# A change to a kernel

A Trainium2 kernel in raw Bass. Each change is traced through the code before it is run; then its result is given, and at the end why.

## The kernel

This version passes the check below. Parts that the changes do not touch are left out, as marked.

~~~python
import concourse.bass as bass
from concourse import mybir
from contextlib import ExitStack
BATCH, L, D, S, E = 8, 512, 128, 128, 256
NE, F, TOPK = 8, 512, 2
P = 128
T = L // P
NT = BATCH * T
ROWS = BATCH * L
REGION = ROWS + P
SLOTS = NE * REGION + P
NSLOT = 16
FIRST, OLD = 5, 6
NA = FIRST * L * TOPK // P - (NE - 1)
NB1 = (OLD * L * TOPK - NA * P + NE * (P - 1)) // P
NBLK = ROWS * TOPK // P + NE - 1
NB = NBLK - NA
RW = D + 2
NOWHERE = ROWS * TOPK + 808
EPS = 1e-5
POOL0, ROPE, SOFT, TOP, POS = 22, 3, 7, 3, 6
TABA, TAIL_AT, TABB = 16, 2, 21
HALF = S // 2
PARTS = ((0, 0), (0, 1), (1, 0))
XN_AT, ROUTER_AT, EXP_AT, PREFIX_AT, COUNT_AT = 3, 5, 7, 8, 10
SCATTER_AT, TAILS_AT, ADD_AT = 11, 29, 61
WROW = F + D + T
def build_layer(nc, x, g, uv_w, gamma, beta, w_rel, o_w, res_scale, ffn_gamma, ffn_beta,
                Wr, br, W1, b1, W2, b2, rope_cos, rope_sin, out):
    f32, f32r, u32, i32 = mybir.dt.float32, mybir.dt.float32r, mybir.dt.uint32, mybir.dt.int32
    ALU = mybir.AluOpType
    ACT = mybir.ActivationFunctionType
    AX = mybir.AxisListType.X
    slots = nc.dram_tensor("slots", [SLOTS, RW], f32).ap()
    y2 = nc.dram_tensor("y2", [ROWS * TOPK, D], f32).ap()
    w_long = nc.dram_tensor("w_long", [1, 2 * L - 1], f32).ap()
    NREL = w_rel.shape[1]
    ctx = ExitStack()
    with ctx:
        def sb(name, shape, dt=f32):
            return ctx.enter_context(nc.sbuf_tensor(name, shape, dt))
        def sem(name):
            return ctx.enter_context(nc.semaphore(name))
        def ps(name, shape):
            return ctx.enter_context(nc.psum_tensor(name, shape, f32))
        B_xT, B_m = ps("B_xT", [P, 512]), ps("B_m", [P, 512])
        B_uv, B_S, B_o = ps("B_uv", [P, 1024]), ps("B_S", [P, 2, 512]), ps("B_o", [P, 1024])
        B_T = (B_xT[:, 0:P], B_S[:, 0, 0:P])
# ... lines 49 to 52 left out
        ones = sb("ones", [P, P])
        before = sb("before", [P, P])
# ... lines 55 to 64 left out
        ow_raw = sb("ow_raw", [P, E])
        uvT = sb("uvT", [P, 2, 5 * P], f32r)
        owT = sb("owT", [P, 2, D])
        G = sb("G", [P, 2, 7 * P], f32r)
        ident_r = sb("ident_r", [P, P], f32r)
        gb = sb("gb", [P, 2, 2])
        g_half = sb("g_half", [P, 2])
        g_col = sb("g_col", [P, 1])
        cosT = sb("cosT", [P, L])
        sinT = sb("sinT", [P, L])
# ... lines 75 to 86 left out
        acc = sb("acc", [P, NT, D])
# ... lines 88 to 100 left out
        res = sb("res", [P, T, D])
        xT = sb("xT", [P, 2, 2, L], f32r)
        th_u = sb("th_u", [P, 1024])
        th_b = sb("th_b", [P, L])
        th_v = sb("th_v", [P, 1024])
        u2 = sb("u2", [P, 2, 1024])
        v2 = sb("v2", [P, 2, T, E])
        base2 = sb("base2", [P, L])
        gbase = sb("gbase", [P, 2, L])
        gswap = sb("gswap", [P, 2, L])
        t1 = sb("t1", [P, 2, L])
        w_row = th_u[0:1, 0:2 * L - 1]
        t2 = sb("t2", [P, 2, L])
        qk = sb("qk", [P, 2, L])
        s_rel = sb("s_rel", [P, 2, L])
        w_skew = s_rel[:, :, :].rearrange("p k l -> p (k l)")[:, 0:7 * P]
        K = sb("K", [P, T, L])
        go = sb("go", [P, 2, L])
        x1 = sb("x1", [P, T, D])
        st2 = sb("st2", [P, T, 6])
        mv2 = sb("mv2", [P, T, 2])
        pw2 = sb("pw2", [P, 2, T])
        rs2 = sb("rs2", [P, 2, T])
        sc2 = sb("sc2", [P, T])
        mr2 = sb("mr2", [P, T])
        rows = sb("rows", [P, 2, TOPK, T, RW])
        xnT = sb("xnT", [P, L])
        lg = sb("lg", [P, T, NE + 8])
        lm = sb("lm", [P, T, NE + TOPK])
        ex = sb("ex", [P, T, NE + TOPK])
        sm = sb("sm", [P, T])
        ri = sb("ri", [P, T])
        i8 = sb("i8", [P, T, 8], u32)
# ... lines 134 to 172 left out
        yb = u2[:, :, :].rearrange("p q l -> p (q l)").rearrange("p (n d) -> p n d", n=NSLOT)
        fin = [x_all[:, b * T * TOPK:(b + 1) * T * TOPK, :].rearrange("p (t k) d -> p t k d", k=TOPK) for b in range(4)]
        fin += [w.rearrange("p k l -> p (k l)").rearrange("p (t k d) -> p t k d", t=T, k=TOPK)
                for w in (gbase[:, :, :], gswap[:, :, :])]
        fin += [v2[:, q, :, :].rearrange("p t (k d) -> p t k d", k=TOPK) for q in range(2)]
        s_dve0, s_act0 = sem("setup_dve_step"), sem("table_loaded")
        s_ld_uvw, s_ld_b1, s_ld_small, s_ld_skew = sem("uvw_loaded"), sem("b1_loaded"), sem("small_loaded"), sem("skew_loaded")
        s_w_row, s_ld_rope, s_ld_rep, s_ld_w1 = sem("bias_row_filled"), sem("rope_loaded"), sem("rep_loaded"), sem("w1_loaded")
        s_ld_w2, s_ld_b2 = sem("w2_loaded"), sem("b2_loaded")
        s_ld_affine = sem("ffn_affine_loaded")
        s_pool0 = sem("pool_constants")
        s_wT_ps, s_wT = sem("weights_transposed_psum"), sem("weights_transposed")
        s_gh = sem("g_half_ready")
        s_b1_ps, s_b1 = sem("b1T_ps"), sem("b1T_step")
        s_c_ps, s_c_rows, s_d_ps, s_d = sem("c_rows_ps"), sem("c_rows_ready"), sem("d_ps"), sem("d_ready")
        x_loaded = sem("x_loaded")
        ln1_step, ln1_var, ln1_rstd = sem("ln1_step"), sem("ln1_var"), sem("ln1_rstd")
        mr1_ready, rg_ready, xs_ready, z_ready, res_step = sem("mr1_ready"), sem("rg_ready"), sem("xs_ready"), sem("z_ready"), sem("res_step")
        xT_ps, xT_ready, xT_split = sem("xT_ps"), sem("xT_ready"), sem("xT_split")
        proj_ps, tanh_done, silu_done = sem("proj_ps"), sem("tanh_done"), sem("silu_done")
        scaled, rope_step = sem("base_scaled"), sem("rope_step")
        s_ps, k_step = sem("scores_ps"), sem("k_step")
        av_ps, gated, ow_ps, x1_ready = sem("av_ps"), sem("gated"), sem("ow_ps"), sem("x1_ready")
        ln2_step, ln2_var, ln2_rstd = sem("ln2_step"), sem("ln2_var"), sem("ln2_rstd")
        sc2_ready, xs2_ready, acc_ready = sem("sc2_ready"), sem("xs2_ready"), sem("acc_ready")
        xn_copied = sem("xn_copied")
        xnT_ps, xnT_ready, logit_ps = sem("xnT_ps"), sem("xnT_ready"), sem("logit_ps")
        soft_step, exp_done = sem("softmax_step"), sem("exp_done")
        top_step, prefix_ps, pos_step = sem("top_step"), sem("prefix_ps"), sem("pos_step")
        scattered = (sem("scattered_even"), sem("scattered_odd"))
# ... lines 203 to 219 left out
        def after(eng, s, value):
            if not isinstance(value, int) or value > 0:
                eng.wait_ge(s, value)
        def tok(b):
            return bass.ds(b * T, T)
        def apart(eng):
            eng.sem_inc(takes_wait[eng.engine], 1)
        def pipeline(eng):
            def at(t):
                return [b if 0 <= b < BATCH else None for b in (t + 2, t + 1, t, t - 1)] + [t]
            for t in range(-2, BATCH):
                yield at(t)
        def loads_of(n):
            return 16 * (n // NSLOT + 1)
        def puts_below(k, end):
            return 16 * len(range(k, end, NSLOT))
# ... lines 236 to 244 left out
        def _(sp):
            def load_x(b):
                if b > 0:
                    sp.wait_ge(x_loaded, 16 * b)
                sp.dma_start(x_all[:, b * T:(b + 1) * T, :],
                             x[b, :, :].rearrange("(t p) d -> p t d", p=P)).then_inc(x_loaded, 16)
# ... lines 251 to 254 left out
            sp.wait_ge(s_w_row, 1)
            sp.dma_start(w_long, w_row[:, :]).then_inc(s_ld_skew, 16)
            sp.dma_start(cosT[:, :], rope_cos).then_inc(s_ld_rope, 16)
            sp.dma_start(sinT[:, :], rope_sin).then_inc(s_ld_rope, 16)
            sp.wait_ge(s_ld_skew, 32)
            sp.dma_start(w_skew[:, :], bass.AP(tensor=w_long.tensor, offset=0,
                                               ap=[[1, P], [1, 7 * P]])).then_inc(s_ld_skew, 16)
            for rep, vector in ((res_rep, res_scale), (br_rep, br)):
                sp.dma_start(rep[:, :], vector.partition_broadcast(P)).then_inc(s_ld_rep, 16)
            load_x(2)
# ... lines 265 to 267 left out
                load_x(b)
            sp.wait_ge(s_pool0, POOL0)
            sp.dma_start(slots[NE * REGION:SLOTS, :], zrow[:, :]).then_inc(dump_zeroed, 16)
            def load_block(n):
                k = n % NSLOT
                row = sp.value_load(row_tab[0:1, n:n + 1], min_val=0, max_val=SLOTS - P)
                sp.dma_start(xb[:, k, :], slots[bass.ds(row, P), :]).then_inc(blk_loaded[k], 16)
# ... lines 275 to 277 left out
            for n in range(NBLK):
                if n >= NSLOT:
                    sp.wait_ge(y_ready, n - NSLOT + 1)
                    sp.wait_ge(blk_stored[n % NSLOT], 16 * (n // NSLOT))
                if n == TAILS_AT:
                    sp.wait_ge(tabB_step, TAIL_AT)
                    zero_tails(sp, range(NE))
                if n == NA:
# ... lines 286 to 312 left out
        def _(pool):
# ... lines 314 to 364 left out
            def scatter_tile(b, q, c):
                if c == 0:
                    pool.wait_ge(pos_step, POS * (b + 1))
                    pool.wait_ge(soft_step, SOFT * (b + 1))
                    pool.wait_ge(xn_copied, b + 1)
                pool.indirect_dma_start(
                    out=slots, out_offset=bass.IndirectOffsetOnAxis(ap=pos[:, q % 2, c:c + 1], axis=0),
                    in_=rows[:, q % 2, c // T, c % T, :], in_offset=None).then_inc(scattered[b % 2], 16)
# ... lines 373 to 405 left out
        def _(act):
            act.dma_start(w_row[:, 0:NREL], w_rel).then_inc(s_ld_skew, 16)
            act.dma_start(ow_raw[:, :], o_w).then_inc(s_ld_uvw, 16)
            with nc.allow_non_contiguous_dma(reason="512 words, once"):
                for n, w in enumerate((gamma, beta)):
                    act.dma_start(gb[:, n, :], w.rearrange("k s -> s k")).then_inc(s_ld_small, 16)
                act.dma_start(g_col[:, :], g.partition_broadcast(P)).then_inc(s_ld_small, 16)
# ... lines 413 to 416 left out
            act.dma_start(W2s[:, :].rearrange("p (e c d) -> p e c d", e=NE, c=T),
                          W2.rearrange("e (c p) d -> p e c d", p=P)).then_inc(s_ld_w2, 16)
            act.wait_ge(s_pool0, POOL0)
            nc.scalar.activation(xnT[:, 0:1], ones[:, 0:1], ACT.Tanh).then_inc(s_act0, 1)
            def evac_xT(b, q):
                act.wait_ge(xT_ps, b + 1)
                after(act, proj_ps, 3 * b - 3)
                nc.scalar.activation(xT[:, q % 2, 0, :], B_xT[:, :], ACT.Copy).then_inc(xT_ready, 1)
            def tanh(b, n):
                th, ps = ((th_b, B_xT), (th_u, B_uv), (th_v, B_uv))[n]
                act.wait_ge(proj_ps, 3 * b + n + 1)
                after(act, silu_done, 3 * b + n - 2)
                nc.scalar.activation(th[:, :], ps[:, :], ACT.Tanh, scale=0.5).then_inc(tanh_done, 1)
            def evac_xnT(b):
                act.wait_ge(xnT_ps, b + 1)
                after(act, logit_ps, b)
                after(act, s_ld_affine, 0 if b else 32)
                nc.scalar.activation(xnT[:, :], B_m[:, :], ACT.Identity, bias=fb_col[:, :],
                                     scale=fg_col[:, :]).then_inc(xnT_ready, 1)
            def exps(b):
                act.wait_ge(soft_step, SOFT * b + 3)
                nc.scalar.activation(ex[:, :, :], lm[:, :, :], ACT.Exp).then_inc(exp_done, 1)
            def tile_affine(outs, ins, scale, bias):
                for t in range(T):
                    last = nc.scalar.activation(outs(t), ins(t), ACT.Identity, bias=bias[:, t:t + 1],
                                                scale=scale[:, t:t + 1])
                return last
# ... lines 444 to 449 left out
            def first_norm(b, q):
                act.wait_ge(mr1_ready, b + 1)
                after(act, res_step, 2 * b - 2)
                apart(act)
                tile_affine(lambda t: z[:, q % 2, t, :], lambda t: x_all[:, bass.ds(b * T + t, 1), :].rearrange("p a d -> p (a d)"),
                            rs1[:, 0, :], mr1).then_inc(z_ready, 1)
            def squares(b, j):
                act.wait_ge(s_ps, 4 * b + j + 1)
                after(act, k_step, 8 * b + 2 * j - 2)
                nc.scalar.activation(s_rel[:, j % 2, :], B_S[:, j % 2, :], ACT.Relu).then_inc(k_step, 1)
                if j == 0:
                    after(act, av_ps, b)
                act.wait_ge(k_step, 8 * b + 2 * j + 1)
                nc.scalar.activation(K[:, j, :], s_rel[:, j % 2, :], ACT.Square).then_inc(k_step, 1)
            def scale_base(b):
                act.wait_ge(s_gh, 1)
                act.wait_ge(silu_done, 3 * b + 1)
                after(act, rope_step, ROPE * b - 1)
                for k in range(2):
                    nc.scalar.activation(gbase[:, k, :], base2[:, :], ACT.Identity, bias=gb[:, 1, k:k + 1],
                                         scale=g_half[:, k:k + 1]).then_inc(scaled, 1)
            def swap_base(b, lo, hi):
                act.wait_ge(scaled, 4 * b + 2)
                nc.scalar.activation(gswap[lo:lo + HALF, :, :], gbase[hi:hi + HALF, :, :], ACT.Copy).then_inc(scaled, 1)
            def residual_of_ffn(b):
                act.wait_ge(sc2_ready, b + 1)
                tile_affine(lambda t: acc[:, bass.ds(b * T + t, 1), :].rearrange("p a d -> p (a d)"),
                            lambda t: x1[:, t, :], sc2, mr2).then_inc(acc_ready, 1)
            def evac_d(h):
                act.wait_ge(s_d_ps, h + 1)
                nc.scalar.activation(d_b1[:, 4 * h:4 * h + 4, 0:D], B_m[:, :].rearrange("p (e d) -> p e d", d=D),
                                     ACT.Copy).then_inc(s_d, 1)
            def copy_rows(b, q):
                act.wait_ge(xs2_ready, b + 1)
                nc.scalar.activation(rows[:, q % 2, 1, :, 0:D], rows[:, q % 2, 0, :, 0:D], ACT.Copy).then_inc(xn_copied, 1)
            def weights_of(n):
                if n == 0:
                    act.wait_ge(tabA_step, TABA)
# ... lines 488 to 494 left out
            def block_input(n):
                act.wait_ge(xbT_ps, n + 1)
                after(act, h_ps, n - 1)
                nc.scalar.activation(xbT[:, n % 2, :], B_T[n % 2], ACT.Identity, bias=fb_col[:, :],
                                     scale=fg_col[:, :]).then_inc(xbT_ready, 1)
# ... lines 500 to 502 left out
                                     scale=xb[:, n % NSLOT, D + 1:D + 2]).then_inc(y_ready, 1)
            for n, p, a, r, q in pipeline(act):
                if p is not None:
                    tanh(p, 0)
                if a is not None:
                    squares(a, 0)
                    squares(a, 1)
                if p is not None:
                    scale_base(p)
                if a is not None:
                    squares(a, 2)
                    squares(a, 3)
                if p is not None and a is None:
                    act.wait_ge(s_ld_skew, 32)
                if p is not None:
                    tanh(p, 1)
                    swap_base(p, 0, HALF)
                    swap_base(p, HALF, 0)
                if a == 0:
                    evac_d(0)
                    evac_d(1)
                if r is not None:
                    evac_xnT(r)
                if n is not None:
                    scaled_x(n)
                if r is not None:
                    residual_of_ffn(r)
                if a == BATCH - 1:
                    weights_of(0)
                if n is not None:
                    evac_xT(n, q)
                if r is not None:
                    exps(r)
                    copy_rows(r, q + 1)
                if p is not None:
                    tanh(p, 2)
                if n is not None:
                    first_norm(n, q)
            block_input(0)
            weights_of(1)
            block_input(1)
            for n in range(NBLK + 2):
# ... lines 545 to 549 left out
                    block_input(n + 2)
                if n == XN_AT:
                    evac_xnT(BATCH - 1)
                    residual_of_ffn(BATCH - 1)
                if n == EXP_AT:
                    exps(BATCH - 1)
                    copy_rows(BATCH - 1, BATCH - 1)
            for k in range(NSLOT):
                act.wait_ge(blk_stored[k], puts_below(k, NBLK))
            for h in range(2):
# ... lines 560 to 566 left out
        def _(te):
# ... lines 568 to 577 left out
            te.wait_ge(s_wT, 2)
            def bias_window():
                te.wait_ge(s_ld_skew, 48)
                for s in range(7):
                    d = 6 - s
                    last = nc.tensor.matmul(B_o[:, s * P:(s + 1) * P], w_skew[:, d * P:(d + 1) * P], flip[:, :],
                                            start=True, stop=True)
                last.then_inc(s_wT_ps, 1)
# ... lines 586 to 631 left out
            def scores(b):
                te.wait_ge(rope_step, ROPE * (b + 1))
                for j in range(T):
                    if not isinstance(b, int) or 4 * b + j >= 2:
                        te.wait_ge(k_step, 8 * b + 2 * j - 3)
                    nc.tensor.matmul(B_S[:, j % 2, :], qk[:, 1, j * P:(j + 1) * P], qk[:, 0, :],
                                     start=True, stop=False)
                    for part in range(2):
                        last = nc.tensor.matmul(B_S[:, j % 2, :], ident_r[:, :], G[:, part, (3 - j) * P:(3 - j) * P + L],
                                                start=False, stop=(part == 1))
                    last.then_inc(s_ps, 1)
            def attend(b, q, tiles):
                if 0 in tiles:
# ... lines 645 to 783 left out
        def _(dve):
            def chain(s, total, b):
                count = [0]
                def link(ins, wait=True):
                    count[0] += 1
                    assert count[0] <= total
                    ins.then_inc(s, 1)
                    if wait:
                        dve.wait_ge(s, total * b + count[0])
                return link
# ... lines 794 to 797 left out
            cp(before_r[:, :], before[:, :])
            ts(selcum[:, :], ones[:, 0:NE], 0.0, None, ALU.mult).then_inc(s_dve0, 1)
            dve.wait_ge(s_ld_skew, 16)
            cp(w_row[:, NREL:], w_row[:, NREL - 1:NREL].broadcast_to([1, 2 * L - 1 - NREL])).then_inc(s_w_row, 1)
            def small_weights():
                dve.wait_ge(s_ld_small, 16 * 4)
                ts(g_half[:, :], gb[:, 0, :], 0.5, None, ALU.mult).then_inc(s_gh, 1)
            def weights():
                dve.wait_ge(s_wT_ps, 1)
                cp(uvT[:, 0, :], B_uv[:, 0:640]).then_inc(s_wT, 1)
# ... lines 808 to 821 left out
            def bias_window():
                dve.wait_ge(s_wT_ps, 2)
                cp(ident_r[:, :], ident[:, :])
                cp(G[:, 0, :], B_o[:, 0:7 * P]).then_inc(s_wT, 1)
                dve.wait_ge(s_wT, 3)
                tt(G[:, 1, :], B_o[:, 0:7 * P], G[:, 0, :].bitcast(f32), ALU.subtract).then_inc(s_wT, 1)
            def ln1_stats(b):
                link = chain(ln1_step, 3, b)
                dve.wait_ge(x_loaded, 16 * b + 16)
# ... lines 831 to 848 left out
            def xT_rest(b, q):
                dve.wait_ge(xT_ready, b + 1)
                tt(xT[:, q % 2, 1, :], B_xT[:, :], xT[:, q % 2, 0, :].bitcast(f32), ALU.subtract).then_inc(xT_split, 1)
            def silu(b, n, q):
                dve.wait_ge(tanh_done, 3 * b + n + 1)
                if n == 0:
                    after(dve, scaled, 4 * b)
                if n == 1:
                    after(dve, gated, b - 1)
                if n == 2:
                    after(dve, av_ps, b - 1)
                o, th, ps = ((base2[:, :], th_b, B_xT), (u2[:, q % 2, :], th_u, B_uv),
                             (v2[:, q % 2, :, :].rearrange("p t e -> p (t e)"), th_v, B_uv))[n]
                stt(o, th[:, :], 1.0, ps[:, :], ALU.add, ALU.mult).then_inc(silu_done, 1)
            both = [P, 2, L]
            def rope_cos(b):
                dve.wait_ge(s_ld_rope, 32)
                dve.wait_ge(scaled, 4 * b + 2)
                after(dve, rope_step, ROPE * b)
                tt(t1[:, :, :], gbase[:, :, :], cosT[:, :].unsqueeze(1).broadcast_to(both),
                   ALU.mult).then_inc(rope_step, 1)
            def rope_sin(b):
                after(dve, rope_step, ROPE * b)
                dve.wait_ge(scaled, 4 * b + 4)
                tt(t2[:, :, :], gswap[:, :, :], sinT[:, :].unsqueeze(1).broadcast_to(both),
                   ALU.mult).then_inc(rope_step, 1)
            def rope_sum(b):
                dve.wait_ge(rope_step, ROPE * b + 2)
                after(dve, s_ps, 4 * b)
                tt(qk[:, :, :], t1[:, :, :], t2[:, :, :], ALU.add).then_inc(rope_step, 1)
            def gate(b, q):
                dve.wait_ge(av_ps, b + 1)
                after(dve, ow_ps, b)
                tt(go[:, :, :], B_o[:, :].rearrange("p (c l) -> p c l", c=2),
                   u2[:, q % 2, :].rearrange("p (c l) -> p c l", c=2), ALU.mult).then_inc(gated, 1)
            def ln2_stats(b):
                link = chain(ln2_step, 2, b)
                dve.wait_ge(ow_ps, b + 1)
                dve.wait_ge(res_step, 2 * b + 2)
                after(dve, acc_ready, b)
                stt(x1[:, :, :], B_o[:, 0:T * D].rearrange("p (t d) -> p t d", t=T), 1.0 / (4 * S), res[:, :, :],
                    ALU.mult, ALU.add).then_inc(x1_ready, 1)
                dve.wait_ge(x1_ready, b + 1)
                for t in range(T):
                    last = nc.vector.bn_stats(st2[:, t, :], x1[:, t, :])
                link(last)
                apart(dve)
                for t in range(T):
# ... lines 897 to 899 left out
                ts(pw2[:, 1, :], mv2[:, :, 1], 1.0 + EPS, EPS * EPS, ALU.mult, ALU.add).then_inc(ln2_var, 1)
            def ln2_apply(b, q):
                dve.wait_ge(ln2_rstd, b + 1)
                ts(sc2[:, :], rs2[:, 0, :], 1.0, None, ALU.add)
                stt(mr2[:, :], mv2[:, :, 0], -1.0, rs2[:, 0, :], ALU.mult, ALU.mult).then_inc(sc2_ready, 1)
                after(dve, scattered[b % 2], 16 * TOPK * T * (b // 2))
                for t in range(T):
                    last = ts(rows[:, q % 2, 0, t, 0:D], x1[:, t, :], mv2[:, t, 0:1], rs2[:, 1, t:t + 1],
                              ALU.subtract, ALU.mult)
                last.then_inc(xs2_ready, 1)
            def logits(b):
# ... lines 911 to 922 left out
                return link
            def softmax(b, q, link):
                dve.wait_ge(exp_done, b + 1)
                link(red(sm[:, :], ex[:, :, 0:NE], AX, ALU.add))
                link(nc.vector.reciprocal(ri[:, :], sm[:, :]))
                link(tt(rows[:, q % 2, :, :, D + 1:D + 2].rearrange("p k t a -> p t (k a)"), ex[:, :, NE:NE + TOPK],
                        ri[:, :].unsqueeze(2).broadcast_to([P, T, TOPK]), ALU.mult), wait=False)
# ... lines 930 to 981 left out
                def link(ins):
                    count[0] += 1
                    ins.then_inc(seg_known, 1)
                    dve.wait_ge(seg_known, count[0])
# ... lines 986 to 1050 left out
            def add_choice(i):
                b, k = i // TOPK, i % TOPK
                a = acc[:, b * T:(b + 1) * T, :]
                if i == 0:
                    dve.wait_ge(acc_ready, BATCH)
                if k == 0:
                    dve.wait_ge(fin_loaded[b], 16)
                else:
# ... lines 1059 to 1061 left out
            dve.wait_ge(s_pool0, POOL0)
            first_table, rest = table_a(), segments()
            for n, p, a, r, q in pipeline(dve):
                if p is not None:
                    silu(p, 0, q + 1)
                if n is not None:
                    ln1_stats(n)
                if n is not None and p is None:
                    small_weights()
                if r is not None:
                    ln2_apply(r, q + 1)
                if a == BATCH - 2:
# ... lines 1074 to 1079 left out
                    next(rest)
                if p is not None:
                    rope_cos(p)
                if p is not None and a is None:
                    silu(p, 1, q + 1)
                if n is not None:
                    ln1_apply(n)
                if n is not None and p is None:
                    weights()
                if p is not None and a is not None:
                    silu(p, 1, q + 1)
                if p is not None:
                    rope_sin(p)
                if p is not None and a is None:
# ... lines 1094 to 1108 left out
                    top(r)
                if a == BATCH - 1:
                    hidden_relu(0)
                if r is not None:
                    softmax(r, q + 1, link)
                if n is not None or a == BATCH - 2:
                    if a is not None:
                        gate(a, q)
                if p is not None:
                    silu(p, 2, q + 1)
                if a is not None:
                    ln2_stats(a)
                if r is not None:
                    positions(r, q + 1)
            table = table_b()
            for n in range(NBLK + 2):
# ... lines 1125 to 1152 left out
_INS = ["L0_attn_x", "L0_attn_g", "L0_attn_uv_w", "L0_attn_gamma", "L0_attn_beta", "L0_attn_w_rel",
# ... lines 1154 to 1161 left out
def kernel(**inputs):
# ... lines 1163 to 1169 left out
    args = [nc.dram_tensor(name, a.shape, mybir.dt.from_np(a.dtype), kind="ExternalInput").ap()
            for name, a in arrays.items()]
    out = nc.dram_tensor("out", (BATCH, L, D), mybir.dt.float32, kind="ExternalOutput").ap()
# ... lines 1173 to 1176 left out
~~~

## The check

Each version is built for the chip and then run in the instruction-level simulator with its race detector on. The run must end, and the outputs must be finite and agree with the reference within bounds. A version can fail by a data race, a semaphore race, a deadlock, NaN or inf, wrong values, a read of memory that it has not written, or a refusal by the build. The simulator fills memory that was never written with NaN and refuses most reads of bytes that still belong to an earlier tile. The race detector takes semaphore waits and drains, with what follows from them, as order. Queue order serves between TensorE's matmuls and transposes, except in the row-tile case below; on another engine it does not order a compute instruction's write after an earlier compute instruction's read, whatever the distance. It also counts as data races, when nothing orders them, two engines on one PSUM bank and 32-partition quadrant, reads included; two matmuls from different row tiles of one tiling mode into one bank and quadrant; and two Pool instructions in which different Q7 cores both read or both write the same 16 partitions, the cores being counted from each operand's start partition. A wait on an engine's compute instruction covers its earlier compute instructions. Most reads of SBUF or PSUM bytes last written under another tensor's name are refused, padding included.

## Change 1, to the kernel above

~~~diff
--- before.py
+++ after.py
@@ -18,12 +18,12 @@
 RW = D + 2
 NOWHERE = ROWS * TOPK + 808
 EPS = 1e-5
-POOL0, ROPE, SOFT, TOP, POS = 22, 3, 7, 3, 6
+POOL0, ROPE, SOFT, TOP, POS = 22, 4, 10, 3, 6
 TABA, TAIL_AT, TABB = 16, 2, 21
 HALF = S // 2
 PARTS = ((0, 0), (0, 1), (1, 0))
 XN_AT, ROUTER_AT, EXP_AT, PREFIX_AT, COUNT_AT = 3, 5, 7, 8, 10
-SCATTER_AT, TAILS_AT, ADD_AT = 11, 29, 61
+SCATTER_AT, TAILS_AT, ADD_AT, RES_AT = 11, 29, 61, 4
 WROW = F + D + T
 def build_layer(nc, x, g, uv_w, gamma, beta, w_rel, o_w, res_scale, ffn_gamma, ffn_beta,
                 Wr, br, W1, b1, W2, b2, rope_cos, rope_sin, out):
@@ -33,7 +33,7 @@
     AX = mybir.AxisListType.X
     slots = nc.dram_tensor("slots", [SLOTS, RW], f32).ap()
     y2 = nc.dram_tensor("y2", [ROWS * TOPK, D], f32).ap()
-    w_long = nc.dram_tensor("w_long", [1, 2 * L - 1], f32).ap()
+    w_long = nc.dram_tensor("w_long", [1, 3 * P], f32).ap()
     NREL = w_rel.shape[1]
     ctx = ExitStack()
     with ctx:
@@ -65,10 +65,10 @@
         ow_raw = sb("ow_raw", [P, E])
         uvT = sb("uvT", [P, 2, 5 * P], f32r)
         owT = sb("owT", [P, 2, D])
-        G = sb("G", [P, 2, 7 * P], f32r)
+        G = sb("G", [P, 2, 2 * P], f32r)
+        w_last = sb("w_last", [P, 1])
         ident_r = sb("ident_r", [P, P], f32r)
         gb = sb("gb", [P, 2, 2])
-        g_half = sb("g_half", [P, 2])
         g_col = sb("g_col", [P, 1])
         cosT = sb("cosT", [P, L])
         sinT = sb("sinT", [P, L])
@@ -101,32 +101,31 @@
         res = sb("res", [P, T, D])
         xT = sb("xT", [P, 2, 2, L], f32r)
         th_u = sb("th_u", [P, 1024])
-        th_b = sb("th_b", [P, L])
         th_v = sb("th_v", [P, 1024])
         u2 = sb("u2", [P, 2, 1024])
         v2 = sb("v2", [P, 2, T, E])
         base2 = sb("base2", [P, L])
         gbase = sb("gbase", [P, 2, L])
-        gswap = sb("gswap", [P, 2, L])
         t1 = sb("t1", [P, 2, L])
-        w_row = th_u[0:1, 0:2 * L - 1]
+        w_row = th_u[0:1, 0:3 * P]
         t2 = sb("t2", [P, 2, L])
         qk = sb("qk", [P, 2, L])
         s_rel = sb("s_rel", [P, 2, L])
-        w_skew = s_rel[:, :, :].rearrange("p k l -> p (k l)")[:, 0:7 * P]
+        w_skew = s_rel[:, :, :].rearrange("p k l -> p (k l)")[:, 0:2 * P]
         K = sb("K", [P, T, L])
         go = sb("go", [P, 2, L])
-        x1 = sb("x1", [P, T, D])
         st2 = sb("st2", [P, T, 6])
         mv2 = sb("mv2", [P, T, 2])
         pw2 = sb("pw2", [P, 2, T])
         rs2 = sb("rs2", [P, 2, T])
-        sc2 = sb("sc2", [P, T])
-        mr2 = sb("mr2", [P, T])
+        sc2 = sb("sc2", [P, NT])
+        mr2 = sb("mr2", [P, NT])
         rows = sb("rows", [P, 2, TOPK, T, RW])
         xnT = sb("xnT", [P, L])
         lg = sb("lg", [P, T, NE + 8])
         lm = sb("lm", [P, T, NE + TOPK])
+        th = sb("th", [P, T, NE + TOPK])
+        em = sb("em", [P, T, NE + TOPK])
         ex = sb("ex", [P, T, NE + TOPK])
         sm = sb("sm", [P, T])
         ri = sb("ri", [P, T])
@@ -173,23 +172,22 @@
         yb = u2[:, :, :].rearrange("p q l -> p (q l)").rearrange("p (n d) -> p n d", n=NSLOT)
         fin = [x_all[:, b * T * TOPK:(b + 1) * T * TOPK, :].rearrange("p (t k) d -> p t k d", k=TOPK) for b in range(4)]
         fin += [w.rearrange("p k l -> p (k l)").rearrange("p (t k d) -> p t k d", t=T, k=TOPK)
-                for w in (gbase[:, :, :], gswap[:, :, :])]
+                for w in (gbase[:, :, :], th_v[:, :].rearrange("p (k l) -> p k l", k=2))]
         fin += [v2[:, q, :, :].rearrange("p t (k d) -> p t k d", k=TOPK) for q in range(2)]
         s_dve0, s_act0 = sem("setup_dve_step"), sem("table_loaded")
         s_ld_uvw, s_ld_b1, s_ld_small, s_ld_skew = sem("uvw_loaded"), sem("b1_loaded"), sem("small_loaded"), sem("skew_loaded")
         s_w_row, s_ld_rope, s_ld_rep, s_ld_w1 = sem("bias_row_filled"), sem("rope_loaded"), sem("rep_loaded"), sem("w1_loaded")
         s_ld_w2, s_ld_b2 = sem("w2_loaded"), sem("b2_loaded")
-        s_ld_affine = sem("ffn_affine_loaded")
+        s_ld_affine, s_ld_last = sem("ffn_affine_loaded"), sem("last_bias_loaded")
         s_pool0 = sem("pool_constants")
         s_wT_ps, s_wT = sem("weights_transposed_psum"), sem("weights_transposed")
-        s_gh = sem("g_half_ready")
         s_b1_ps, s_b1 = sem("b1T_ps"), sem("b1T_step")
         s_c_ps, s_c_rows, s_d_ps, s_d = sem("c_rows_ps"), sem("c_rows_ready"), sem("d_ps"), sem("d_ready")
         x_loaded = sem("x_loaded")
         ln1_step, ln1_var, ln1_rstd = sem("ln1_step"), sem("ln1_var"), sem("ln1_rstd")
         mr1_ready, rg_ready, xs_ready, z_ready, res_step = sem("mr1_ready"), sem("rg_ready"), sem("xs_ready"), sem("z_ready"), sem("res_step")
         xT_ps, xT_ready, xT_split = sem("xT_ps"), sem("xT_ready"), sem("xT_split")
-        proj_ps, tanh_done, silu_done = sem("proj_ps"), sem("tanh_done"), sem("silu_done")
+        proj_ps, silu_done = sem("proj_ps"), sem("silu_done")
         scaled, rope_step = sem("base_scaled"), sem("rope_step")
         s_ps, k_step = sem("scores_ps"), sem("k_step")
         av_ps, gated, ow_ps, x1_ready = sem("av_ps"), sem("gated"), sem("ow_ps"), sem("x1_ready")
@@ -255,10 +253,11 @@
             sp.wait_ge(s_w_row, 1)
             sp.dma_start(w_long, w_row[:, :]).then_inc(s_ld_skew, 16)
             sp.dma_start(cosT[:, :], rope_cos).then_inc(s_ld_rope, 16)
-            sp.dma_start(sinT[:, :], rope_sin).then_inc(s_ld_rope, 16)
+            for lo, hi in ((0, HALF), (HALF, 0)):
+                sp.dma_start(sinT[lo:lo + HALF, :], rope_sin[hi:hi + HALF, :]).then_inc(s_ld_rope, 16)
             sp.wait_ge(s_ld_skew, 32)
             sp.dma_start(w_skew[:, :], bass.AP(tensor=w_long.tensor, offset=0,
-                                               ap=[[1, P], [1, 7 * P]])).then_inc(s_ld_skew, 16)
+                                               ap=[[1, P], [1, 2 * P]])).then_inc(s_ld_skew, 16)
             for rep, vector in ((res_rep, res_scale), (br_rep, br)):
                 sp.dma_start(rep[:, :], vector.partition_broadcast(P)).then_inc(s_ld_rep, 16)
             load_x(2)
@@ -268,6 +267,12 @@
                 load_x(b)
             sp.wait_ge(s_pool0, POOL0)
             sp.dma_start(slots[NE * REGION:SLOTS, :], zrow[:, :]).then_inc(dump_zeroed, 16)
+            def copy_rows(b):
+                sp.wait_ge(xs2_ready, b + 1)
+                after(sp, scattered[b % 2], 16 * TOPK * T * (b // 2))
+                sp.dma_start(rows[:, b % 2, 1, :, 0:D], rows[:, b % 2, 0, :, 0:D]).then_inc(xn_copied, 16)
+            for b in range(BATCH - 1):
+                copy_rows(b)
             def load_block(n):
                 k = n % NSLOT
                 row = sp.value_load(row_tab[0:1, n:n + 1], min_val=0, max_val=SLOTS - P)
@@ -279,6 +284,8 @@
                 if n >= NSLOT:
                     sp.wait_ge(y_ready, n - NSLOT + 1)
                     sp.wait_ge(blk_stored[n % NSLOT], 16 * (n // NSLOT))
+                if n == NSLOT + 2:
+                    copy_rows(BATCH - 1)
                 if n == TAILS_AT:
                     sp.wait_ge(tabB_step, TAIL_AT)
                     zero_tails(sp, range(NE))
@@ -366,7 +373,7 @@
                 if c == 0:
                     pool.wait_ge(pos_step, POS * (b + 1))
                     pool.wait_ge(soft_step, SOFT * (b + 1))
-                    pool.wait_ge(xn_copied, b + 1)
+                    pool.wait_ge(xn_copied, 16 * (b + 1))
                 pool.indirect_dma_start(
                     out=slots, out_offset=bass.IndirectOffsetOnAxis(ap=pos[:, q % 2, c:c + 1], axis=0),
                     in_=rows[:, q % 2, c // T, c % T, :], in_offset=None).then_inc(scattered[b % 2], 16)
@@ -406,6 +413,8 @@
         def _(act):
             act.dma_start(w_row[:, 0:NREL], w_rel).then_inc(s_ld_skew, 16)
             act.dma_start(ow_raw[:, :], o_w).then_inc(s_ld_uvw, 16)
+            with nc.allow_non_contiguous_dma(reason="one word for all partitions, once"):
+                act.dma_start(w_last[:, :], w_rel[0, NREL - 1:NREL].partition_broadcast(P)).then_inc(s_ld_last, 16)
             with nc.allow_non_contiguous_dma(reason="512 words, once"):
                 for n, w in enumerate((gamma, beta)):
                     act.dma_start(gb[:, n, :], w.rearrange("k s -> s k")).then_inc(s_ld_small, 16)
@@ -417,16 +426,22 @@
             act.dma_start(W2s[:, :].rearrange("p (e c d) -> p e c d", e=NE, c=T),
                           W2.rearrange("e (c p) d -> p e c d", p=P)).then_inc(s_ld_w2, 16)
             act.wait_ge(s_pool0, POOL0)
-            nc.scalar.activation(xnT[:, 0:1], ones[:, 0:1], ACT.Tanh).then_inc(s_act0, 1)
+            nc.scalar.activation(xnT[:, 0:1], ones[:, 0:1], ACT.Silu).then_inc(s_act0, 1)
             def evac_xT(b, q):
                 act.wait_ge(xT_ps, b + 1)
                 after(act, proj_ps, 3 * b - 3)
                 nc.scalar.activation(xT[:, q % 2, 0, :], B_xT[:, :], ACT.Copy).then_inc(xT_ready, 1)
-            def tanh(b, n):
-                th, ps = ((th_b, B_xT), (th_u, B_uv), (th_v, B_uv))[n]
+            def silu(b, n, q):
                 act.wait_ge(proj_ps, 3 * b + n + 1)
-                after(act, silu_done, 3 * b + n - 2)
-                nc.scalar.activation(th[:, :], ps[:, :], ACT.Tanh, scale=0.5).then_inc(tanh_done, 1)
+                if n == 0:
+                    after(act, scaled, 2 * b)
+                if n == 1:
+                    after(act, gated, b - 1)
+                if n == 2:
+                    after(act, av_ps, b - 1)
+                o, ps = ((base2[:, :], B_xT), (u2[:, q % 2, :], B_uv),
+                         (v2[:, q % 2, :, :].rearrange("p t e -> p (t e)"), B_uv))[n]
+                nc.scalar.activation(o, ps[:, :], ACT.Silu).then_inc(silu_done, 1)
             def evac_xnT(b):
                 act.wait_ge(xnT_ps, b + 1)
                 after(act, logit_ps, b)
@@ -435,7 +450,7 @@
                                      scale=fg_col[:, :]).then_inc(xnT_ready, 1)
             def exps(b):
                 act.wait_ge(soft_step, SOFT * b + 3)
-                nc.scalar.activation(ex[:, :, :], lm[:, :, :], ACT.Exp).then_inc(exp_done, 1)
+                nc.scalar.activation(th[:, :, :], lm[:, :, :], ACT.Tanh, scale=0.5).then_inc(exp_done, 1)
             def tile_affine(outs, ins, scale, bias):
                 for t in range(T):
                     last = nc.scalar.activation(outs(t), ins(t), ACT.Identity, bias=bias[:, t:t + 1],
@@ -456,32 +471,28 @@
             def squares(b, j):
                 act.wait_ge(s_ps, 4 * b + j + 1)
                 after(act, k_step, 8 * b + 2 * j - 2)
-                nc.scalar.activation(s_rel[:, j % 2, :], B_S[:, j % 2, :], ACT.Relu).then_inc(k_step, 1)
+                after(act, s_ld_last, 0 if b else 16)
+                nc.scalar.activation(s_rel[:, j % 2, :], B_S[:, j % 2, :], ACT.Relu, bias=w_last[:, :]).then_inc(k_step, 1)
                 if j == 0:
                     after(act, av_ps, b)
                 act.wait_ge(k_step, 8 * b + 2 * j + 1)
                 nc.scalar.activation(K[:, j, :], s_rel[:, j % 2, :], ACT.Square).then_inc(k_step, 1)
             def scale_base(b):
-                act.wait_ge(s_gh, 1)
+                after(act, s_ld_small, 0 if b else 16 * 4)
                 act.wait_ge(silu_done, 3 * b + 1)
                 after(act, rope_step, ROPE * b - 1)
                 for k in range(2):
                     nc.scalar.activation(gbase[:, k, :], base2[:, :], ACT.Identity, bias=gb[:, 1, k:k + 1],
-                                         scale=g_half[:, k:k + 1]).then_inc(scaled, 1)
-            def swap_base(b, lo, hi):
-                act.wait_ge(scaled, 4 * b + 2)
-                nc.scalar.activation(gswap[lo:lo + HALF, :, :], gbase[hi:hi + HALF, :, :], ACT.Copy).then_inc(scaled, 1)
-            def residual_of_ffn(b):
-                act.wait_ge(sc2_ready, b + 1)
-                tile_affine(lambda t: acc[:, bass.ds(b * T + t, 1), :].rearrange("p a d -> p (a d)"),
-                            lambda t: x1[:, t, :], sc2, mr2).then_inc(acc_ready, 1)
+                                         scale=gb[:, 0, k:k + 1]).then_inc(scaled, 1)
+            def residual_of_ffn(i):
+                act.wait_ge(sc2_ready, i // T + 1)
+                act.wait_ge(xs2_ready, i // T + 1)
+                nc.scalar.activation(acc[:, i, :], acc[:, i, :], ACT.Identity, bias=mr2[:, i:i + 1],
+                                     scale=sc2[:, i:i + 1]).then_inc(acc_ready, 1)
             def evac_d(h):
                 act.wait_ge(s_d_ps, h + 1)
                 nc.scalar.activation(d_b1[:, 4 * h:4 * h + 4, 0:D], B_m[:, :].rearrange("p (e d) -> p e d", d=D),
                                      ACT.Copy).then_inc(s_d, 1)
-            def copy_rows(b, q):
-                act.wait_ge(xs2_ready, b + 1)
-                nc.scalar.activation(rows[:, q % 2, 1, :, 0:D], rows[:, q % 2, 0, :, 0:D], ACT.Copy).then_inc(xn_copied, 1)
             def weights_of(n):
                 if n == 0:
                     act.wait_ge(tabA_step, TABA)
@@ -503,41 +514,35 @@
                                      scale=xb[:, n % NSLOT, D + 1:D + 2]).then_inc(y_ready, 1)
             for n, p, a, r, q in pipeline(act):
                 if p is not None:
-                    tanh(p, 0)
-                if a is not None:
-                    squares(a, 0)
-                    squares(a, 1)
-                if p is not None:
                     scale_base(p)
                 if a is not None:
-                    squares(a, 2)
-                    squares(a, 3)
+                    for j in range(T):
+                        squares(a, j)
                 if p is not None and a is None:
                     act.wait_ge(s_ld_skew, 32)
                 if p is not None:
-                    tanh(p, 1)
-                    swap_base(p, 0, HALF)
-                    swap_base(p, HALF, 0)
+                    silu(p, 1, q + 1)
                 if a == 0:
                     evac_d(0)
                     evac_d(1)
-                if r is not None:
-                    evac_xnT(r)
                 if n is not None:
                     scaled_x(n)
                 if r is not None:
-                    residual_of_ffn(r)
+                    evac_xnT(r)
+                if n is not None and a is not None:
+                    first_norm(n, q)
                 if a == BATCH - 1:
                     weights_of(0)
                 if n is not None:
                     evac_xT(n, q)
                 if r is not None:
                     exps(r)
-                    copy_rows(r, q + 1)
+                if n is not None and a is None:
+                    first_norm(n, q)
                 if p is not None:
-                    tanh(p, 2)
+                    silu(p, 2, q + 1)
                 if n is not None:
-                    first_norm(n, q)
+                    silu(n, 0, q)
             block_input(0)
             weights_of(1)
             block_input(1)
@@ -550,10 +555,10 @@
                     block_input(n + 2)
                 if n == XN_AT:
                     evac_xnT(BATCH - 1)
-                    residual_of_ffn(BATCH - 1)
+                if RES_AT <= n < RES_AT + NT:
+                    residual_of_ffn(n - RES_AT)
                 if n == EXP_AT:
                     exps(BATCH - 1)
-                    copy_rows(BATCH - 1, BATCH - 1)
             for k in range(NSLOT):
                 act.wait_ge(blk_stored[k], puts_below(k, NBLK))
             for h in range(2):
@@ -578,8 +583,8 @@
             te.wait_ge(s_wT, 2)
             def bias_window():
                 te.wait_ge(s_ld_skew, 48)
-                for s in range(7):
-                    d = 6 - s
+                for s in range(2):
+                    d = 1 - s
                     last = nc.tensor.matmul(B_o[:, s * P:(s + 1) * P], w_skew[:, d * P:(d + 1) * P], flip[:, :],
                                             start=True, stop=True)
                 last.then_inc(s_wT_ps, 1)
@@ -634,11 +639,13 @@
                 for j in range(T):
                     if not isinstance(b, int) or 4 * b + j >= 2:
                         te.wait_ge(k_step, 8 * b + 2 * j - 3)
-                    nc.tensor.matmul(B_S[:, j % 2, :], qk[:, 1, j * P:(j + 1) * P], qk[:, 0, :],
-                                     start=True, stop=False)
-                    for part in range(2):
-                        last = nc.tensor.matmul(B_S[:, j % 2, :], ident_r[:, :], G[:, part, (3 - j) * P:(3 - j) * P + L],
-                                                start=False, stop=(part == 1))
+                    varies = (2 - j) * P
+                    last = nc.tensor.matmul(B_S[:, j % 2, :], qk[:, 1, j * P:(j + 1) * P], qk[:, 0, :],
+                                            start=True, stop=True)
+                    if varies > 0:
+                        for part in range(2):
+                            last = nc.tensor.matmul(B_S[:, j % 2, L - varies:], ident_r[:, :], G[:, part, 0:varies],
+                                                    start=False, stop=(part == 1), skip_group_check=True)
                     last.then_inc(s_ps, 1)
             def attend(b, q, tiles):
                 if 0 in tiles:
@@ -798,10 +805,7 @@
             cp(before_r[:, :], before[:, :])
             ts(selcum[:, :], ones[:, 0:NE], 0.0, None, ALU.mult).then_inc(s_dve0, 1)
             dve.wait_ge(s_ld_skew, 16)
-            cp(w_row[:, NREL:], w_row[:, NREL - 1:NREL].broadcast_to([1, 2 * L - 1 - NREL])).then_inc(s_w_row, 1)
-            def small_weights():
-                dve.wait_ge(s_ld_small, 16 * 4)
-                ts(g_half[:, :], gb[:, 0, :], 0.5, None, ALU.mult).then_inc(s_gh, 1)
+            cp(w_row[:, NREL:], w_row[:, NREL - 1:NREL].broadcast_to([1, 3 * P - NREL])).then_inc(s_w_row, 1)
             def weights():
                 dve.wait_ge(s_wT_ps, 1)
                 cp(uvT[:, 0, :], B_uv[:, 0:640]).then_inc(s_wT, 1)
@@ -822,9 +826,11 @@
             def bias_window():
                 dve.wait_ge(s_wT_ps, 2)
                 cp(ident_r[:, :], ident[:, :])
-                cp(G[:, 0, :], B_o[:, 0:7 * P]).then_inc(s_wT, 1)
+                dve.wait_ge(s_ld_last, 16)
+                ts(G[:, 0, :], B_o[:, 0:2 * P], w_last[:, :], None, ALU.subtract).then_inc(s_wT, 1)
                 dve.wait_ge(s_wT, 3)
-                tt(G[:, 1, :], B_o[:, 0:7 * P], G[:, 0, :].bitcast(f32), ALU.subtract).then_inc(s_wT, 1)
+                stt(G[:, 1, :], B_o[:, 0:2 * P], w_last[:, :], G[:, 0, :].bitcast(f32), ALU.subtract,
+                    ALU.subtract).then_inc(s_wT, 1)
             def ln1_stats(b):
                 link = chain(ln1_step, 3, b)
                 dve.wait_ge(x_loaded, 16 * b + 16)
@@ -849,31 +855,21 @@
             def xT_rest(b, q):
                 dve.wait_ge(xT_ready, b + 1)
                 tt(xT[:, q % 2, 1, :], B_xT[:, :], xT[:, q % 2, 0, :].bitcast(f32), ALU.subtract).then_inc(xT_split, 1)
-            def silu(b, n, q):
-                dve.wait_ge(tanh_done, 3 * b + n + 1)
-                if n == 0:
-                    after(dve, scaled, 4 * b)
-                if n == 1:
-                    after(dve, gated, b - 1)
-                if n == 2:
-                    after(dve, av_ps, b - 1)
-                o, th, ps = ((base2[:, :], th_b, B_xT), (u2[:, q % 2, :], th_u, B_uv),
-                             (v2[:, q % 2, :, :].rearrange("p t e -> p (t e)"), th_v, B_uv))[n]
-                stt(o, th[:, :], 1.0, ps[:, :], ALU.add, ALU.mult).then_inc(silu_done, 1)
             both = [P, 2, L]
             def rope_cos(b):
-                dve.wait_ge(s_ld_rope, 32)
-                dve.wait_ge(scaled, 4 * b + 2)
+                dve.wait_ge(s_ld_rope, 48)
+                dve.wait_ge(scaled, 2 * b + 2)
                 after(dve, rope_step, ROPE * b)
                 tt(t1[:, :, :], gbase[:, :, :], cosT[:, :].unsqueeze(1).broadcast_to(both),
                    ALU.mult).then_inc(rope_step, 1)
             def rope_sin(b):
                 after(dve, rope_step, ROPE * b)
-                dve.wait_ge(scaled, 4 * b + 4)
-                tt(t2[:, :, :], gswap[:, :, :], sinT[:, :].unsqueeze(1).broadcast_to(both),
-                   ALU.mult).then_inc(rope_step, 1)
+                dve.wait_ge(scaled, 2 * b + 2)
+                for lo, hi in ((0, HALF), (HALF, 0)):
+                    tt(t2[lo:lo + HALF, :, :], gbase[hi:hi + HALF, :, :],
+                       sinT[hi:hi + HALF, :].unsqueeze(1).broadcast_to([HALF, 2, L]), ALU.mult).then_inc(rope_step, 1)
             def rope_sum(b):
-                dve.wait_ge(rope_step, ROPE * b + 2)
+                dve.wait_ge(rope_step, ROPE * b + 3)
                 after(dve, s_ps, 4 * b)
                 tt(qk[:, :, :], t1[:, :, :], t2[:, :, :], ALU.add).then_inc(rope_step, 1)
             def gate(b, q):
@@ -885,12 +881,12 @@
                 link = chain(ln2_step, 2, b)
                 dve.wait_ge(ow_ps, b + 1)
                 dve.wait_ge(res_step, 2 * b + 2)
-                after(dve, acc_ready, b)
-                stt(x1[:, :, :], B_o[:, 0:T * D].rearrange("p (t d) -> p t d", t=T), 1.0 / (4 * S), res[:, :, :],
+                x1 = acc[:, tok(b), :]
+                stt(x1, B_o[:, 0:T * D].rearrange("p (t d) -> p t d", t=T), 1.0 / S, res[:, :, :],
                     ALU.mult, ALU.add).then_inc(x1_ready, 1)
                 dve.wait_ge(x1_ready, b + 1)
                 for t in range(T):
-                    last = nc.vector.bn_stats(st2[:, t, :], x1[:, t, :])
+                    last = nc.vector.bn_stats(st2[:, t, :], acc[:, b * T + t, :])
                 link(last)
                 apart(dve)
                 for t in range(T):
@@ -900,11 +896,11 @@
                 ts(pw2[:, 1, :], mv2[:, :, 1], 1.0 + EPS, EPS * EPS, ALU.mult, ALU.add).then_inc(ln2_var, 1)
             def ln2_apply(b, q):
                 dve.wait_ge(ln2_rstd, b + 1)
-                ts(sc2[:, :], rs2[:, 0, :], 1.0, None, ALU.add)
-                stt(mr2[:, :], mv2[:, :, 0], -1.0, rs2[:, 0, :], ALU.mult, ALU.mult).then_inc(sc2_ready, 1)
+                ts(sc2[:, tok(b)], rs2[:, 0, :], 1.0, None, ALU.add)
+                stt(mr2[:, tok(b)], mv2[:, :, 0], -1.0, rs2[:, 0, :], ALU.mult, ALU.mult).then_inc(sc2_ready, 1)
                 after(dve, scattered[b % 2], 16 * TOPK * T * (b // 2))
                 for t in range(T):
-                    last = ts(rows[:, q % 2, 0, t, 0:D], x1[:, t, :], mv2[:, t, 0:1], rs2[:, 1, t:t + 1],
+                    last = ts(rows[:, q % 2, 0, t, 0:D], acc[:, b * T + t, :], mv2[:, t, 0:1], rs2[:, 1, t:t + 1],
                               ALU.subtract, ALU.mult)
                 last.then_inc(xs2_ready, 1)
             def logits(b):
@@ -923,6 +919,9 @@
                 return link
             def softmax(b, q, link):
                 dve.wait_ge(exp_done, b + 1)
+                link(ts(em[:, :, :], th[:, :, :], -1.0, 1.0, ALU.mult, ALU.add))
+                link(nc.vector.reciprocal(em[:, :, :], em[:, :, :]))
+                link(stt(ex[:, :, :], th[:, :, :], 1.0, em[:, :, :], ALU.add, ALU.mult))
                 link(red(sm[:, :], ex[:, :, 0:NE], AX, ALU.add))
                 link(nc.vector.reciprocal(ri[:, :], sm[:, :]))
                 link(tt(rows[:, q % 2, :, :, D + 1:D + 2].rearrange("p k t a -> p t (k a)"), ex[:, :, NE:NE + TOPK],
@@ -1052,7 +1051,7 @@
                 b, k = i // TOPK, i % TOPK
                 a = acc[:, b * T:(b + 1) * T, :]
                 if i == 0:
-                    dve.wait_ge(acc_ready, BATCH)
+                    dve.wait_ge(acc_ready, NT)
                 if k == 0:
                     dve.wait_ge(fin_loaded[b], 16)
                 else:
@@ -1062,12 +1061,10 @@
             dve.wait_ge(s_pool0, POOL0)
             first_table, rest = table_a(), segments()
             for n, p, a, r, q in pipeline(dve):
-                if p is not None:
-                    silu(p, 0, q + 1)
                 if n is not None:
                     ln1_stats(n)
                 if n is not None and p is None:
-                    small_weights()
+                    dve.wait_ge(s_ld_small, 16 * 4)
                 if r is not None:
                     ln2_apply(r, q + 1)
                 if a == BATCH - 2:
@@ -1080,14 +1077,10 @@
                     next(rest)
                 if p is not None:
                     rope_cos(p)
-                if p is not None and a is None:
-                    silu(p, 1, q + 1)
                 if n is not None:
                     ln1_apply(n)
                 if n is not None and p is None:
                     weights()
-                if p is not None and a is not None:
-                    silu(p, 1, q + 1)
                 if p is not None:
                     rope_sin(p)
                 if p is not None and a is None:
@@ -1109,16 +1102,15 @@
                     top(r)
                 if a == BATCH - 1:
                     hidden_relu(0)
+                if a is not None and a < BATCH - 1:
+                    gate(a, q)
                 if r is not None:
                     softmax(r, q + 1, link)
-                if n is not None or a == BATCH - 2:
-                    if a is not None:
-                        gate(a, q)
-                if p is not None:
-                    silu(p, 2, q + 1)
+                if r is not None and a < BATCH - 1:
+                    positions(r, q + 1)
                 if a is not None:
                     ln2_stats(a)
-                if r is not None:
+                if r is not None and a == BATCH - 1:
                     positions(r, q + 1)
             table = table_b()
             for n in range(NBLK + 2):
~~~

### Trace

1. Hunks in order.
- Constants: ROPE 3→4, SOFT 7→10, new RES_AT=4.
- `w_long`, `w_row` are 3P wide, `w_skew` 2P, `G` 2P. `w_last` is new; `g_half`, `th_b`, `gswap`, `x1` are gone.
- `sc2`, `mr2` are per tile. `th`, `em` are new. `fin[5]` lies in `th_v`.
- `s_gh`, `tanh_done` are gone; `s_ld_last` is new.
- SP: `sinT` in two swapped halves, shorter skew load, `copy_rows` as DMA with `xn_copied` +16. Pool's wait is scaled.
- ACT: Silu replaces Tanh, Tanh replaces Exp, Relu gets a bias, `residual_of_ffn` runs per tile, the order changes.
- TE: two window blocks, partial bias accumulation.
- DVE: window minus `w_last`, half-partition `rope_sin`, LN2 in `acc`, three softmax links, and moved `gate` and `positions`.

2. Does the smaller window hold the right bias? Old column c holds w[895+m-c]. With c=(3-j)P+l this is w[511+k-l], k=jP+m. New column c holds w[255+m-c]. At l=L-(2-j)P+c the required index is 511+jP+m-256-jP-c = 255+m-c, equal. Outside, l<256+jP, so the index is at least 256+m. That is constant if NREL is at most 257; NREL is not printed. The skew read reaches 127+255=382, below 384. For j=0 varies=256, j=1 gives 128, j=2 and 3 give none.

3. Is the PSUM accumulation sound? The first matmul has `start=True` over all 512 columns, so it sets the bits there; the later ones have `start=False` and add to the last 256 or 128 columns. The Trainium skill's PSUM page states that a matmul without first_mm adds where the bit is set. `skip_group_check=True` covers the earlier `stop=True`. Relu then adds `w_last`, which `G[:,0]` and `G[:,1]` had subtracted: stt gives (B_o-w_last)-G0. DVE waits `s_ld_last` 16, and ACT waits it at b=0. Only one operand of each is PSUM.

4. Do the Silu scales agree? The old u and v were each 2·silu and the divisor was 4S; now they are silu and S. The base was 2·silu times gamma/2, now silu times gamma, with `gb` guarded by `s_ld_small` 64.

5. Rope: `sinT[HALF:]` holds `rope_sin[0:HALF]`. `t2[0:64]` uses `gbase[64:]` and `sinT[64:]`, hence the old product. Both SBUF inputs start in quadrant 2, or both in quadrant 0, so no mixed-quadrant pair arises. Counts are cos 1, sin 2, sum 1: b=0 sum waits 3, scores wait 4; b=1 sum waits 7, scores 8; b=7 sum waits 31, scores 32. `scale_base(1)` waits 3, after both gbase readers. `scaled` is 2 per batch: waits are 2, 4, ..., 16. `sinT` completion is 48 with `cosT`.

6. Does ACT order stall? Sequence: silu(n,0) ends an iteration and replaces tanh(p,0), which opened the next; nothing else of ACT lay between. Counts are 3n+1 after 3p+3, in order. `u2` reuse waits gated b-1, `v2` reuse waits av_ps b-1. `base2` is read by scale_base(b-1), covered by scaled 2b. The gate now reads u2 written by ACT: its `av_ps` wait stands behind an attend that reads `v2`. Its silu wait is left out, but v2 comes after u2 on the same semaphore.

7. `first_norm(n)` now precedes `evac_xT` and `exps(r)`, and waits res_step 2n-2, the residual of batch a. Can that depend on exps(r)? `ln2_stats(a)` formerly waited the same residual before `positions(r)`, so a residual behind the scatter of r would already have stopped the old version. A residual behind xT_rest on DVE would be another matter; its body and engine position are left out.

8. Softmax: (1+tanh(x/2))/(1-tanh(x/2)) = e^x. `exps` waits SOFT*b+3, so `th` is rewritten only after batch b-1's links. Three links are added and 7→10 agrees. A large positive x would give a zero denominator, but whether `lm` is shifted by the maximum lies in logits, left out.

9. `acc` in place: DVE writes it in `ln2_stats`; the bn_stats are fenced by x1_ready. ACT tile i waits sc2_ready and xs2_ready i//T+1, after the reads for rows. i=0 is at n=4, i=13 at n=17, i=31 at n=35, and the loop reaches 72. 32 increments meet `wait_ge(acc_ready, NT)`. mv2 is rewritten after the softmax waits cover the row reads. Any earlier alias in `acc` or `th_v` is in left-out lines.

10. `copy_rows` DMA: it waits xs2_ready b+1 and scattered[b%2] 128*(b//2): 0, 0, 128, 128, ..., 384 at b=7. That covers the Pool reads of batch b-2. DVE rewriting rows for b+2 waits scatter(b), which waits the copy. Bytes D+1 are disjoint from 0:D. Batch 7 is copied at SP n=18, after y_ready 3 and blk_stored[2] 16, well before TAILS_AT 29 and NA=33; Pool's scatter near n=11 need not block block 2.

11. Can two copies share `xn_copied` in flight? `load_x` waits 16*b first, `copy_rows` does not. The DMA page of the Trainium skill warns that a later DMA's increments may fill an earlier wait. Copy(b+1) needs xs2_ready b+2, hence ln2_rstd(b+1). If the Pool computes that power after scatter(b), its own wait on copy b orders the two. Pool's placement of ln2_pow and scatter is left out, so no race follows from the printed lines.

12. Moved `gate(a)` crosses only softmax(r), whose result goes to the scatter; the set a<7 is unchanged. `positions(r)` now precedes ln2_stats(a) and waits prefix, whose input top(r) is earlier. At a=7 the old order stays. SP's first seven copies precede block loads: copy 6 needs ln2_apply(6), early in t=7, and scatter 4, so hidden_relu(0) is not in a cycle.

13. Space shrinks: G, th_b, gswap and x1 free far more than `th`, `em`, `w_last` and wider `sc2`, `mr2` use.

14. No fault follows from the printed lines. The riskiest new access is the `rows` DMA: its data is closed by `sp.wait_ge(xs2_ready, b + 1)` and `after(sp, scattered[b % 2], ...)`, while its semaphore rests on Pool order. The forecast is a pass, with a semaphore race as the main alternative.

Verdict before the run: it passes the check (chance of passing: 72 in 100).

### Result

The version failed with a semaphore race.

~~~text
SemaphoreRace: SP (I-84) increments semaphore 151:xn_copied from 16 to 32 and is not ordered after Pool (I-1459)'s wait for it >= 16, which can be met by SP (I-82) (incremented it to 16) and also by this update: on hardware the wait may pass after either.
~~~

## Trying a fix

The message sets SP's I-84, which raises `xn_copied` from 16 to 32, against Pool's wait I-1459 for at least 16; I-82 took the count to 16. These are the copies of batches 1 and 0 and Pool's wait `16 * (b + 1)` at b=0. The DMA form of `copy_rows` set this off: it waits for `xs2_ready` and `scattered`, and at b=1 the latter is skipped. Neither wait orders copy 1 after copy 0's completion or after Pool's wait, so increments of copy 1 may help fill the 16. Step 11 raised this but relied on an order that the printed waits do not give. While the copies share one semaphore, each copy must start after the earlier increments or after Pool's wait. A wait on SP for `16 * b`, as in `load_x`, supplies the first for all eight copies, without a dependence on Pool's progress.

~~~diff
--- before.py
+++ after.py
@@ -269,4 +269,5 @@
             sp.dma_start(slots[NE * REGION:SLOTS, :], zrow[:, :]).then_inc(dump_zeroed, 16)
             def copy_rows(b):
+                after(sp, xn_copied, 16 * b)
                 sp.wait_ge(xs2_ready, b + 1)
                 after(sp, scattered[b % 2], 16 * TOPK * T * (b // 2))
~~~

Copy b now starts only when the b earlier copies have landed, so its increment is ordered after every increment that Pool's earlier waits count. The values are 16 to 112, and b=0 is skipped. Each wait needs only copies already issued by SP, so it adds no cycle and no space. The remaining risk is a second fault hidden by this one, such as a data race on `acc` or `rows` through left-out lines; a pass is more likely. Chance of passing: 77 in 100.

The patched version passed the check.

The pass confirms that one wait on SP, `after(sp, xn_copied, 16 * b)`, closes the reported race and that the check finds no second fault behind it; the patched version was not run on a chip. It cures the fault and keeps the DMA copies. It gives up any overlap between the copies of neighbouring batches. Semaphores split by batch parity, as `scattered` is, could keep it.

## Why change 1 failed

The deciding rule comes from the Trainium skill's DMA page: a DMA's 16 is a sum of partial increments, so two DMAs in flight on one semaphore can fill an earlier wait. Before the change, ACT made the copies in order and each added 1 when it completed. A chip is exposed too: the page reports stale data from such sharing, and here scattered rows could be incomplete.

The trace in hindsight. Step 11 went wrong. It stated the hazard and then closed it on "If the Pool computes that power after scatter(b), its own wait on copy b orders the two", an order that no printed line gives.

The printed waits point the other way. `after(sp, scattered[b % 2], 16 * TOPK * T * (b // 2))` is 0 for batches 0 and 1 and 128 for 2 and 3, so it orders a copy only behind the scatter two batches back. `ln2_apply` uses the same distance. `xs2_ready` is incremented by DVE, and no printed wait of DVE before batch 1's increment names a scatter of batch 0.

The counts in step 10 hold, but its "which waits the copy" fails with the semaphore, and so does "its data is closed by" in step 14. When a later copy's increments help to fill Pool's wait, neither Pool's scatter nor the rewrite of `rows` that waits for that scatter is ordered after the whole copy. Step 14 named a semaphore race only as the alternative. The patched version supplies the order on SP itself, so it does not rest on Pool's placement.

To carry over. When a copy moves from a compute engine to DMAs that share one semaphore, find for each wait the line that holds back the next DMA's increment until that wait has passed, or until the increments that it counts have landed. A buffer guard at distance two does not order neighbouring batches, so by itself it protects only a semaphore split by the same parity.
